# A change to a kernel

A Trainium2 kernel in Tile for eight cores. Each change is traced through the code before it is run; then its result is given, and at the end why.

## The inputs

From the reference program:

~~~python
kernel_name = 'mk_flamingo_gated_d1_seqx_r4_ab5aec'
~~~

The reference program's inputs, by name, type and shape, before any split over the cores:

~~~text
x: bfloat16 [4, 512, 512]
ctx_2048: bfloat16 [4, 1024, 512]
g_xattn: bfloat16 [1]
g_ffn: bfloat16 [1]
L0_xattn_wq: bfloat16 [512, 512]
L0_xattn_bq: bfloat16 [512]
L0_xattn_wkv: bfloat16 [1024, 512]
L0_xattn_bkv: bfloat16 [1024]
L0_xattn_wp: bfloat16 [512, 512]
L0_xattn_bp: bfloat16 [512]
L0_ffn_gate_w: bfloat16 [512, 1536]
L0_ffn_up_w: bfloat16 [512, 1536]
L0_ffn_down_w: bfloat16 [1536, 512]
L0_ffn_gate_scale: bfloat16 [1536]
L0_ffn_up_scale: bfloat16 [1536]
L0_ffn_down_scale: bfloat16 [512]
~~~

## The kernel

This version passes the check below.

~~~python
from contextlib import ExitStack
import concourse.bass as bass
from concourse import mybir
from concourse.libnrt import PhysicalAddress, get_dma_mask_from_physical
from concourse.masks import make_identity
from concourse.replica_groups import logical_to_physical_core_id
FP = mybir.dt.float32
BF = mybir.dt.bfloat16
U16 = mybir.dt.uint16
I32 = mybir.dt.int32
ACT = mybir.ActivationFunctionType
ALU = mybir.AluOpType
AX = mybir.AxisListType
PSUM = bass.MemoryType.PSUM
SUM_LO, SUM_HI = 1e-20, 1e25
MAGIC = 12582912.0
SCALE = 1.0 / (32.0 ** 0.5)
ALL8 = ("core_a", "core_b", "hbm")
BATCH = ("core_a", "core_b")
def input_shard_spec():
    return {
        "x": (BATCH, "hbm", None),
        "ctx_2048": (BATCH, "hbm", None),
        "L0_xattn_wq": ("hbm", None),
        "L0_xattn_bq": ("hbm",),
        "L0_xattn_wp": (ALL8, None),
        "L0_ffn_gate_w": (BATCH, "hbm"),
        "L0_ffn_up_w": (BATCH, "hbm"),
        "L0_ffn_down_w": (None, ALL8),
        "L0_ffn_gate_scale": ("hbm",),
        "L0_ffn_up_scale": ("hbm",),
        "L0_ffn_down_scale": (ALL8,),
    }
def _phys(arm, r):
    return logical_to_physical_core_id(arm.logical - arm.logical % 8 + r, arm.node_id_4)
def _target(arm, r):
    ph = _phys(arm, r)
    pa = PhysicalAddress.from_phys(ph, node_id=arm.node_id_4)
    return dict(
        pid=pa.pnc,
        routing_id=pa.rid,
        dma_engine_mask=get_dma_mask_from_physical(arm.pa.phys, ph),
    )
def _count(arm, src, dst):
    return bin(get_dma_mask_from_physical(_phys(arm, src), _phys(arm, dst))).count("1")
def kernel(tc, ins, outs):
    nc = tc.nc
    out = outs[0]
    V, S, G, T = nc.vector, nc.scalar, nc.gpsimd, nc.tensor
    POOL = mybir.EngineType.Pool
    with ExitStack() as st:
        sb = st.enter_context(tc.tile_pool(name="sb", bufs=1))
        wk = st.enter_context(tc.tile_pool(name="wk", bufs=2))
        pp = st.enter_context(tc.tile_pool(name="pp", bufs=4))
        ps = st.enter_context(tc.tile_pool(name="ps", bufs=1, space=PSUM))
        def s_tile():
            return ps.tile([128, 2, 512], FP, tag="s", bufs=2, name="s")
        def b_tile(dt=FP):
            return ps.tile([128, 512] if dt == FP else [128, 1024], dt, tag="b", bufs=3, name="b")
        ctx_sb = sb.tile([128, 4, 512], BF, name="ctx_sb")
        cv = ins["ctx_2048"].rearrange("a (t p) c -> p (a t) c", p=128)
        x_sb = sb.tile([128, 2, 512], BF, name="x_sb")
        xv = ins["x"].rearrange("a (t p) c -> p (a t) c", p=128)
        wq_sb = sb.tile([128, 2, 512], BF, name="wq_sb")
        wkv_sb = sb.tile([128, 4, 512], BF, name="wkv_sb", tag="wkv_sb")
        S.dma_start(out=ctx_sb[:, 0:2], in_=cv[:, 0:2])
        nc.sync.dma_start(out=x_sb[:, 0], in_=xv[:, 0])
        wqv = ins["L0_xattn_wq"].rearrange("(t p) c -> p t c", p=128)
        nc.sync.dma_start(out=wq_sb[:, 0], in_=wqv[:, 0])
        S.dma_start(out=ctx_sb[:, 2:4], in_=cv[:, 2:4])
        spid = nc.sync.partition_id()
        h256 = (spid % 2) * 256
        wkv = ins["L0_xattn_wkv"]
        bkv = ins["L0_xattn_bkv"]
        bk_sb = sb.tile([128, 2], BF, name="bk_sb")
        bq_sb = sb.tile([128, 2], BF, name="bq_sb")
        bv_b = sb.tile([128, 256], BF, name="bv_b")
        bp_b = sb.tile([128, 512], BF, name="bp_b")
        g_b = sb.tile([128, 2], BF, name="g_b")
        wp_sb = sb.tile([64, 512], BF, name="wp_sb")
        gud = sb.tile([128, 2304], BF, name="gud")
        sc_b = sb.tile([128, 1600], BF, name="sc_b")
        nc.sync.dma_start(out=wkv_sb[:, 0:2], in_=wkv[bass.ds(h256, 256), :].rearrange("(t p) c -> p t c", p=128))
        nc.sync.dma_start(out=bk_sb[:], in_=bkv[bass.ds(h256, 256)].rearrange("(t p) -> p t", p=128))
        nc.sync.dma_start(out=bq_sb[:], in_=ins["L0_xattn_bq"].rearrange("(t p) -> p t", p=128))
        nc.sync.dma_start(out=wq_sb[:, 1], in_=wqv[:, 1])
        nc.sync.dma_start(out=wkv_sb[:, 2:4], in_=wkv[bass.ds(h256 + 512, 256), :].rearrange("(t p) c -> p t c", p=128))
        nc.sync.dma_start(out=x_sb[:, 1], in_=xv[:, 1])
        nc.sync.dma_start(out=gud[:, 0:768], in_=ins["L0_ffn_gate_w"][:, :])
        nc.sync.dma_start(out=gud[:, 768:1536], in_=ins["L0_ffn_up_w"][:, :])
        nc.sync.dma_start(out=sc_b[:, 0:768], in_=ins["L0_ffn_gate_scale"][:].partition_broadcast(128))
        nc.sync.dma_start(out=sc_b[:, 768:1536], in_=ins["L0_ffn_up_scale"][:].partition_broadcast(128))
        nc.sync.dma_start(out=wp_sb[:], in_=ins["L0_xattn_wp"][:, :])
        nc.sync.dma_start(out=gud[:, 1536:2304].rearrange("p (c o) -> p c o", c=12),
                          in_=ins["L0_ffn_down_w"].rearrange("(c p) o -> p c o", p=128))
        nc.sync.dma_start(out=sc_b[:, 1536:1600], in_=ins["L0_ffn_down_scale"][:].partition_broadcast(128))
        nc.sync.dma_start(out=g_b[:, 1:2], in_=ins["g_ffn"][:].partition_broadcast(128))
        nc.sync.dma_start(out=g_b[:, 0:1], in_=ins["g_xattn"][:].partition_broadcast(128))
        nc.sync.dma_start(out=bv_b[:], in_=bkv[bass.ds(h256 + 512, 256)].partition_broadcast(128))
        nc.sync.dma_start(out=bp_b[:], in_=ins["L0_xattn_bp"][:].partition_broadcast(128))
        ms = tc.manual_schedule(engines={mybir.EngineType.PE, mybir.EngineType.Activation, mybir.EngineType.DVE})
        ms.__enter__()
        junk = sb.tile([128, 512], BF, name="junk")
        V.memset(junk[:], 1.0)
        warm = sb.tile([128, 1], FP, name="warm")
        V.memset(warm[:], 0.0)
        S.activation(warm[:], warm[:], ACT.Tanh)
        ident = sb.tile([128, 128], BF, name="ident")
        make_identity(nc, ident[:])
        ones = sb.tile([128, 1], BF, name="ones")
        V.memset(ones[:], 1.0)
        magic = sb.tile([128, 1], FP, name="magic")
        V.memset(magic[:], MAGIC)
        mhalf = sb.tile([128, 1], FP, name="mhalf")
        V.memset(mhalf[:], -0.5)
        tg = sb.tile([128, 2], FP, name="tg")
        bkf = sb.tile([128, 2], FP, name="bkf")
        bqf = sb.tile([128, 2], FP, name="bqf")
        ctxS = sb.tile([128, 4, 512], BF, name="ctxS")
        ctxR = sb.tile([128, 4, 512], BF, name="ctxR")
        xT = [sb.tile([128, 4, 128], BF, name=f"xT{t}") for t in range(2)]
        xR = [sb.tile([128, 4, 128], BF, name=f"xR{t}") for t in range(2)]
        payp = sb.tile([128, 4, 64], BF, name="payp")
        payg = sb.tile([128, 1536], BF, name="payg")
        payd = sb.tile([128, 12, 64], BF, name="payd")
        allp = sb.tile([128, 8, 256], BF, name="allp")
        allg = sb.tile([128, 8, 1536], BF, name="allg")
        alld = sb.tile([128, 8, 768], BF, name="alld")
        oS = [sb.tile([128, 256], BF, name=f"oS{t}") for t in range(2)]
        oR = [sb.tile([128, 256], BF, name=f"oR{t}") for t in range(2)]
        fin = [sb.tile([128, 512], BF, name=f"fin{t}") for t in range(2)]
        land0 = sb.tile([128, 8, 512], BF, name="land0")
        land1 = [sb.tile([128, 8, 256], BF, name=f"land1{t}") for t in range(2)]
        oS2 = [sb.tile([128, 256], BF, name=f"oS2{t}") for t in range(2)]
        oR2 = [sb.tile([128, 256], BF, name=f"oR2{t}") for t in range(2)]
        fin2 = [sb.tile([128, 512], BF, name=f"fin2{t}") for t in range(2)]
        land2 = [sb.tile([128, 8, 512], BF, name=f"land2{t}") for t in range(2)]
        bad1 = sb.tile([1, 16], FP, name="bad1")
        bad8 = sb.tile([1, 8, 16], FP, name="bad8")
        cc = st.enter_context(tc.collective(
            replica_groups=[list(range(8))],
            shared_outs=[ctxR[:], xR[0][:], xR[1][:], allp[:], allg[:], alld[:], oR[0][:], oR[1][:],
                         land0[:], land1[0][:], land1[1][:],
                         bad8[:], oR2[0][:], oR2[1][:], land2[0][:], land2[1][:]],
            sems=16,
        ))
        s_c, s_x0, s_x1, s_wp, s_wg, s_wd, s_o0, s_o1, s_f0, s_f1, s_f2, s_bad, s_p0, s_p1, s_g0, s_g1 = cc.sems
        def pair_send(dst, src, sem):
            for arm in tc.SwitchCoreId([POOL]):
                me = arm.logical % 8
                cc.remote_dma(dst[:], src[:], remote_sem=sem, **_target(arm, me ^ 1))
                cc.wait_inc(sem, _count(arm, me ^ 1, me), acquire=[dst[:]])
        def transpose4(dst, src_blocks, copier):
            n = src_blocks[0].shape[0]
            p = b_tile(BF)
            for k in range(4):
                T.transpose(p[:, k * n:(k + 1) * n], src_blocks[k], ident[:n, :n])
            copier(dst, p[:, 0:4 * n].rearrange("p (k n) -> p k n", k=4))
        def vcopy(o, i):
            V.tensor_copy(o, i)
        def acopy(o, i):
            S.activation(o, i, ACT.Copy)
        def ctx_tile(t):
            transpose4(ctxS[:, :, t * 128:(t + 1) * 128], [ctx_sb[:, t, k * 128:(k + 1) * 128] for k in range(4)], acopy)
        def ln_stats(src, tag):
            stt = wk.tile([128, 6], FP, name=f"st{tag}", tag="bnst")
            V.bn_stats(stt[:], src)
            mv = sb.tile([128, 2], FP, name=f"mv{tag}")
            V.bn_aggr(mv[:], stt[:])
            ve = sb.tile([128, 1], FP, name=f"ve{tag}")
            V.tensor_scalar(ve[:], mv[:, 1:2], 1e-5, None, op0=ALU.add)
            rstd = sb.tile([128, 1], FP, name=f"rstd{tag}")
            G.tensor_tensor(rstd[:], ve[:], mhalf[:], op=ALU.pow)
            return mv[:, 0:1], rstd
        def quant(dst, src, scl, sx, first=None, rest=None):
            rest = rest or V
            n, w = src.shape[0], src.shape[1]
            a = wk.tile([128, 512], FP, name="qa", tag="qa")
            if first is S:
                S.activation(a[:n, :w], src, ACT.Identity, bias=magic[:n], scale=scl)
            else:
                V.tensor_scalar(a[:n, :w], src, scl, MAGIC, op0=ALU.mult, op1=ALU.add)
            b = wk.tile([128, 512], FP, name="qb", tag="qb")
            rest.tensor_scalar(b[:n, :w], a[:n, :w], MAGIC + 127.0, MAGIC - 127.0, op0=ALU.min, op1=ALU.max)
            if sx is None:
                rest.tensor_scalar(dst, b[:n, :w], MAGIC, None, op0=ALU.subtract)
            else:
                rest.tensor_scalar(dst, b[:n, :w], MAGIC, sx, op0=ALU.subtract, op1=ALU.mult)
        xst = {}
        def x_stats(t):
            mean, rstd = ln_stats(x_sb[:, t], f"x{t}")
            xc = wk.tile([128, 512], FP, name="xc", tag="xc")
            V.tensor_scalar(xc[:], x_sb[:, t], mean, None, op0=ALU.subtract)
            am = sb.tile([128, 1], FP, name=f"am{t}")
            V.tensor_reduce(am[:], xc[:], axis=AX.X, op=ALU.max, apply_absolute_value=True)
            xst[t] = rstd, xc, am
        def x_quant(t):
            rstd, xc, am = xst[t]
            sx = sb.tile([128, 1], FP, name=f"sx{t}")
            V.tensor_scalar(sx[:], am[:], rstd[:], 1.0 / 127.0, op0=ALU.mult, op1=ALU.mult)
            V.tensor_scalar(sx[:], sx[:], 1e-8, None, op0=ALU.max)
            iv = sb.tile([128, 1], FP, name=f"iv{t}")
            V.reciprocal(iv[:], sx[:])
            V.tensor_scalar(iv[:], iv[:], rstd[:], None, op0=ALU.mult)
            xd = wk.tile([128, 512], BF, name="xd", tag="xd")
            quant(xd[:], xc[:], iv[:], sx[:])
            xst[t] = xd
        def x_out(t):
            transpose4(xT[t][:], [xst[t][:, k * 128:(k + 1) * 128] for k in range(4)], vcopy)
            pair_send(xR[t], xT[t], (s_x0, s_x1)[t])
        wqT = sb.tile([128, 4, 256], BF, name="wqT")
        wqs, wqi, wqd = [], [], []
        def wq_stats(j):
            am = sb.tile([128, 1], FP, name=f"wam{j}")
            V.tensor_reduce(am[:], wq_sb[:, j], axis=AX.X, op=ALU.max, apply_absolute_value=True)
            sw = sb.tile([128, 1], FP, name=f"wqs{j}")
            V.tensor_scalar(sw[:], am[:], 1.0 / 127.0, 1e-8, op0=ALU.mult, op1=ALU.max)
            iv = sb.tile([128, 1], FP, name=f"wiv{j}")
            V.reciprocal(iv[:], sw[:])
            wqs.append(sw)
            wqi.append(iv)
        def wq_quant(j, rest):
            wd = sb.tile([128, 512], BF, name=f"wd{j}")
            quant(wd[:], wq_sb[:, j], wqi[j][:], None, S, rest)
            wqd.append(wd)
        def wq_out(j):
            transpose4(wqT[:, :, j * 128:(j + 1) * 128], [wqd[j][:, k * 128:(k + 1) * 128] for k in range(4)], vcopy)
        wkvT = sb.tile([128, 4, 512], BF, name="wkvT")
        def wkv_tile(t, copier):
            transpose4(wkvT[:, :, t * 128:(t + 1) * 128], [wkv_sb[:, t, k * 128:(k + 1) * 128] for k in range(4)], copier)
        kT = [sb.tile([128, 1024], BF, name=f"kT{j}") for j in range(2)]
        qT = [sb.tile([128, 4, 128], BF, name=f"qT{j}") for j in range(2)]
        vS = sb.tile([128, 8, 8, 33], BF, name="vS")
        G.memset(vS[:, :, :, 32:33], 1.0)
        def ctx_rhs(half, k):
            return (ctxS, ctxR)[half][:, k, :]
        def k_proj(j, half, act):
            p = b_tile()
            for k in range(4):
                T.matmul(p[:], wkvT[:, k, j * 128:(j + 1) * 128], ctx_rhs(half, k), start=(k == 0), stop=(k == 3))
            o = kT[j][:, half * 512:(half + 1) * 512]
            if act:
                S.activation(o, p[:], ACT.Identity, bias=bkf[:, j:j + 1])
            else:
                V.tensor_scalar(o, p[:], bkf[:, j:j + 1], None, op0=ALU.add)
        def q_proj(j, slot):
            src = (xT[0], xR[0], xR[1], xT[1])[slot]
            p = b_tile()
            for k in range(4):
                T.matmul(p[:, 0:128], wqT[:, k, j * 128:(j + 1) * 128], src[:, k, :], start=(k == 0), stop=(k == 3))
            V.tensor_scalar(qT[j][:, slot, :], p[:, 0:128], wqs[j][:], bqf[:, j:j + 1], op0=ALU.mult, op1=ALU.add)
        def v_proj(kp, act):
            p = b_tile()
            for i in range(2):
                half, kk = kp // 2, (kp % 2) * 2 + i
                for k in range(4):
                    T.matmul(p[:, i * 256:(i + 1) * 256], ctx_rhs(half, k)[:, kk * 128:(kk + 1) * 128], wkvT[:, k, 256:512],
                             start=(k == 0), stop=(k == 3))
            o = vS[:, 2 * kp:2 * kp + 2, :, 0:32]
            i = p[:].rearrange("p (c h d) -> p c h d", c=2, h=8)
            if act:
                S.activation(o, i, ACT.Copy)
            else:
                V.tensor_copy(o, i)
        def prep_exp():
            eb = sb.tile([128, 2304], U16, name="eb")
            em = eb[:].bitcast(BF)
            for lo, hi in ((0, 1536), (1536, 2304)):
                V.tensor_scalar(eb[:, lo:hi], gud[:, lo:hi].bitcast(U16), 0x7F80, None, op0=ALU.bitwise_and)
                V.tensor_scalar(em[:, lo:hi], em[:, lo:hi], 2.0 ** -6, 1.5 * 2.0 ** 20, op0=ALU.max, op1=ALU.mult)
                yield
            xst["em"] = em
        def round_e4m3(E, lo, hi):
            em = xst["em"]
            t1 = wk.tile([128, 768], FP, name="t1", tag="t1")
            E.tensor_tensor(t1[:], gud[:, lo:hi], em[:, lo:hi], op=ALU.add)
            t2 = wk.tile([128, 768], FP, name="t2", tag="t2")
            E.tensor_tensor(t2[:], t1[:], em[:, lo:hi], op=ALU.subtract)
            return t2
        def bcast(dst, src, sem):
            inc = cc.remote_dma_broadcast_einops(dst[:], src, remote_sem=sem, repeat="R p f -> S p R f")
            cc.wait_inc(sem, inc, acquire=[dst[:]])
        def prep_gate_up():
            for E, lo in ((V, 0), (G, 768)):
                t2 = round_e4m3(E, lo, lo + 768)
                E.tensor_tensor(payg[:, lo:lo + 768], t2[:], sc_b[:, lo:lo + 768], op=ALU.mult)
            bcast(allg, payg[:], s_wg)
        def prep_down():
            t2 = round_e4m3(G, 1536, 2304)
            ds2 = sb.tile([128, 64], FP, name="ds2")
            V.tensor_scalar(ds2[:], sc_b[:, 1536:1600], tg[:, 1:2], 0.5, op0=ALU.mult, op1=ALU.mult)
            G.tensor_tensor(payd[:], t2[:].rearrange("p (k i) -> p k i", k=12),
                            ds2[:].unsqueeze(1).broadcast_to([128, 12, 64]), op=ALU.mult)
            bcast(alld, payd[:].rearrange("p k i -> p (k i)"), s_wd)
        def prep_wp():
            am = sb.tile([64, 1], FP, name="wpam")
            V.tensor_reduce(am[:], wp_sb[:], axis=AX.X, op=ALU.max, apply_absolute_value=True)
            sw = sb.tile([64, 1], FP, name="wps")
            V.tensor_scalar(sw[:], am[:], 1.0 / 127.0, 1e-8, op0=ALU.mult, op1=ALU.max)
            iv = sb.tile([64, 1], FP, name="wpiv")
            V.reciprocal(iv[:], sw[:])
            wd = wk.tile([128, 512], BF, name="wd", tag="xd")
            quant(wd[:64], wp_sb[:], iv[:], sw[:])
            yield 0
            transpose4(payp[:], [wd[:64, k * 128:(k + 1) * 128] for k in range(4)], vcopy)
            bcast(allp, payp[:].rearrange("p k n -> p (k n)"), s_wp)
            yield 256
        def gate_w(k, c, base):
            o = base + (c % 6) * 128
            return allg[:, 2 * k + c // 6, o:o + 128]
        def down_w(c, r0, r1):
            return alld[:, r0:r1, c * 64:(c + 1) * 64]
        tiles = [(sl, hp, half) for sl in range(4) for half in range(2) for hp in range(4)]
        s_of, p_of, o_of = {}, {}, {}
        def qk(n):
            sl, hp, half = tiles[n]
            j, r0 = hp // 2, (hp % 2) * 64
            s = s_tile()
            for kk in range(4):
                for hh in range(2):
                    r = r0 + 32 * hh
                    T.matmul(s[:, hh, kk * 128:(kk + 1) * 128],
                             kT[j][r:r + 32, half * 512 + kk * 128: half * 512 + (kk + 1) * 128],
                             qT[j][r:r + 32, sl, :], start=True, stop=True, tile_position=(r, 0))
            s_of[n] = s
        def ex(n):
            p = pp.tile([128, 2, 512], BF, name="p", tag="p")
            S.activation(p[:], s_of.pop(n)[:], ACT.Exp, scale=SCALE)
            p_of[n] = p
        def o_tile():
            return ps.tile([128, 512], FP, tag="o", bufs=1, name="o")
        def o_view(t):
            return t[:, 0:264].rearrange("p (h d) -> p h d", h=8)
        def dummy(t, cols, start=False):
            while cols > 0:
                T.matmul(t[:, 384:512], junk[:, 0:128], junk[:, 128:256], start=start, stop=True, skip_group_check=True)
                cols -= 128
        def scale_rows(dst, op, rc):
            t = wk.tile([128, 256], FP, name="on", tag="on")
            V.tensor_tensor(t[:].rearrange("p (h d) -> p h d", h=8), op[:, :, 0:32],
                            rc[:].unsqueeze(2).broadcast_to([128, 8, 32]), op=ALU.mult)
            V.tensor_tensor(dst, t[:], bv_b[:], op=ALU.add)
        def pv(n):
            sl, hp, half = tiles[n]
            if n % 8 == 0:
                o_of[sl] = o_tile()
            op, p = o_view(o_of[sl]), p_of.pop(n)
            for hh in range(2):
                for kk in range(4):
                    hd = hp * 2 + hh
                    T.matmul(op[:, hd, :], p[:, hh, kk * 128:(kk + 1) * 128], vS[:, half * 4 + kk, hd, :],
                             start=(n % 8 == 0 and hh == 0 and kk == 0), stop=(half == 1 and kk == 3), skip_group_check=True)
        sums = sb.tile([128, 4, 8], FP, name="sums")
        def check_sums():
            ok = sb.tile([128, 32], FP, name="ok")
            fl = sums[:].rearrange("p s h -> p (s h)")
            V.tensor_scalar(ok[:], fl, SUM_LO, None, op0=ALU.is_ge)
            V.scalar_tensor_tensor(ok[:], fl, SUM_HI, ok[:], op0=ALU.is_le, op1=ALU.mult)
            okm = sb.tile([128, 1], FP, name="okm")
            V.tensor_reduce(okm[:], ok[:], axis=AX.X, op=ALU.min)
            bad = sb.tile([128, 1], BF, name="bad")
            V.tensor_scalar(bad[:], okm[:], -1.0, 1.0, op0=ALU.mult, op1=ALU.add)
            pc = o_tile()
            T.matmul(pc[0:1, 0:1], bad[:], ones[:], start=True, stop=True)
            V.memset(bad1[:], 0.0)
            V.tensor_copy(bad1[:, 0:1], pc[0:1, 0:1])
            inc = cc.remote_dma_broadcast_einops(bad8[:], bad1[:], remote_sem=s_bad, repeat="R p f -> S p R f")
            cc.wait_inc(s_bad, inc, acquire=[bad8[:]])
            nbad = sb.tile([1, 1], I32, name="nbad")
            tot = sb.tile([1, 1], FP, name="tot")
            V.tensor_reduce(tot[:], bad8[:], axis=AX.XY, op=ALU.add)
            V.tensor_copy(nbad[:], tot[:])
            return nbad
        def norm(sl, dst):
            op = o_view(o_of[sl])
            V.tensor_copy(sums[:, sl, :], op[:, :, 32])
            rc = wk.tile([128, 8], FP, name="rc", tag="rc")
            V.reciprocal(rc[:], sums[:, sl, :])
            scale_rows(dst, op, rc)
        wr = {}
        def wp_rel():
            gp = G.partition_id()
            wpr = wr[0] = sb.tile([128, 4, 512], BF, name="wpr", tag="wkv_sb")
            hh = (gp % 2) * 128
            src = allp
            for i in range(2):
                for e in range(2):
                    off = (hh + e * 64) if i == 0 else (128 - hh + e * 64)
                    G.tensor_copy(wpr[:, 2 * i + e, :].rearrange("p (r o) -> p r o", r=8), src[:, :, bass.ds(off, 64)])
        def block(t, own, other, dst, tail, v=""):
            am2 = sb.tile([128, 2], FP, name=f"oam2{v or t}")
            V.tensor_reduce(am2[:, 1:2], other[:], axis=AX.X, op=ALU.max, apply_absolute_value=True)
            V.tensor_reduce(am2[:, 0:1], own[:], axis=AX.X, op=ALU.max, apply_absolute_value=True)
            so = sb.tile([128, 1], FP, name=f"so{v or t}")
            V.tensor_tensor(so[:], am2[:, 0:1], am2[:, 1:2], op=ALU.max)
            V.tensor_scalar(so[:], so[:], 1.0 / 127.0, 1e-8, op0=ALU.mult, op1=ALU.max)
            iv = sb.tile([128, 1], FP, name=f"oiv{v or t}")
            V.reciprocal(iv[:], so[:])
            oq = wk.tile([128, 512], BF, name="oq", tag="xd")
            quant(oq[:, 0:256], own[:], iv[:], None)
            quant(oq[:, 256:512], other[:], iv[:], None)
            V.tensor_scalar(so[:], so[:], tg[:, 0:1], None, op0=ALU.mult)
            for _ in range(3):
                yield 0
            oT = sb.tile([128, 4, 128], BF, name=f"oT{v or t}", tag=f"oT{0 if v else t}")
            transpose4(oT[:], [oq[:, k * 128:(k + 1) * 128] for k in range(4)], vcopy)
            yield 512
            yield 0
            p = b_tile()
            for k in range(4):
                T.matmul(p[:], oT[:, k, :], wr[0][:, k, :], start=(k == 0), stop=(k == 3))
                if k == 1:
                    yield 1024
            x1 = sb.tile([128, 512], FP, name=f"x1{v or t}", tag=f"x1{0 if v else t}")
            V.scalar_tensor_tensor(x1[:], p[:], so[:], xb[t][:], op0=ALU.mult, op1=ALU.add)
            mean, rstd = ln_stats(x1[:], f"f{v or t}")
            xn = wk.tile([128, 512], BF, name="xn", tag="xd")
            V.tensor_scalar(xn[:], x1[:], mean, rstd[:], op0=ALU.subtract, op1=ALU.mult)
            yield 1024
            for _ in range(3):
                yield 0
            xnT = sb.tile([128, 4, 128], BF, name=f"xnT{v or t}", tag=f"xnT{0 if v else t}")
            transpose4(xnT[:], [xn[:, k * 128:(k + 1) * 128] for k in range(4)], vcopy)
            yield 512
            yield 0
            fu = sb.tile([128, 12, 128], BF, name=f"fu{v or t}", tag=f"fu{0 if v else t}")
            def act(g, gp, up):
                th = wk.tile([128, 512], FP, name="th", tag="qa")
                S.activation(th[:], gp, ACT.Tanh, scale=0.5)
                tt = wk.tile([128, 512], FP, name="tt", tag="qb")
                V.scalar_tensor_tensor(tt[:], th[:], 1.0, gp, op0=ALU.add, op1=ALU.mult)
                V.tensor_tensor(fu[:, g * 4:(g + 1) * 4, :].rearrange("p c n -> p (c n)"), up, tt[:], op=ALU.mult)
            for g in range(3):
                if tail:
                    s = s_tile()
                    pw = (s[:, 0, :], s[:, 1, :])
                else:
                    pw = (b_tile()[:], b_tile()[:])
                for w, base in ((0, 0), (1, 768)):
                    for c4 in range(4):
                        for k in range(4):
                            T.matmul(pw[w][:, c4 * 128:(c4 + 1) * 128], gate_w(k, g * 4 + c4, base), xnT[:, k, :],
                                     start=(k == 0), stop=(k == 3))
                        if w and c4 == 3:
                            act(g, *pw)
                        yield 512
            p = b_tile()
            nh = 2 if tail else 1
            for h in range(nh):
                cols = slice(h * 512 // nh, (h + 1) * 512 // nh)
                for c in range(12):
                    T.matmul(p[:, cols], fu[:, c, :], down_w(c, h * 8 // nh, (h + 1) * 8 // nh), start=(c == 0), stop=(c == 11))
                    if c < 11:
                        yield 512 // nh
                V.tensor_tensor(dst[:, cols], p[:, cols], x1[:, cols], op=ALU.add)
                yield 1
        def final_send(land, src, sem):
            for arm in tc.SwitchCoreId([POOL]):
                me = arm.logical % 8
                cc.remote_dma(land[:, me, :], src, remote_sem=sem, **_target(arm, 0))
                if me == 0:
                    cc.wait_inc(sem, sum(_count(arm, r, 0) for r in range(8)), acquire=[land[:]])
        def store(land, t, cols):
            with tc.If(spid == 0):
                for hb in range(2):
                    nc.sync.dma_start(out=out.rearrange("b (h q p) c -> q h p b c", h=2, q=2)[t, hb][:, :, cols],
                                      in_=land[:].rearrange("p (b h) c -> h p b c", h=2)[hb])
        own0 = sb.tile([128, 256], BF, name="own0")
        own1 = sb.tile([128, 256], BF, name="own1")
        xb = []
        def run(gens, budget):
            done = 0
            while gens and done < budget:
                c = next(gens[0], None)
                if c is None:
                    gens.pop(0)
                elif c == 0:
                    break
                else:
                    done += c
            return done
        wt = o_tile()
        dummy(wt, 1920, True)
        ctx_tile(0)
        ctx_tile(1)
        x_stats(0)
        wq_stats(0)
        ctx_tile(2)
        ctx_tile(3)
        pair_send(ctxR, ctxS, s_c)
        wq_quant(0, G)
        wkv_tile(0, acopy)
        x_quant(0)
        V.tensor_copy(bkf[:], bk_sb[:])
        V.tensor_copy(bqf[:], bq_sb[:])
        dummy(wt, 512, True)
        k_proj(0, 0, True)
        wkv_tile(1, acopy)
        k_proj(1, 0, True)
        wq_out(0)
        x_out(0)
        dummy(wt, 256, True)
        q_proj(0, 0)
        wq_stats(1)
        wq_quant(1, V)
        qk(0)
        qk(1)
        wkv_tile(2, vcopy)
        wkv_tile(3, vcopy)
        wq_out(1)
        q_proj(1, 0)
        def late_consts():
            S.activation(tg[:], g_b[:], ACT.Tanh)
            for t in range(2):
                b = sb.tile([128, 512], FP, name=f"xb{t}")
                V.scalar_tensor_tensor(b[:], bp_b[:], tg[:, 0:1], x_sb[:, t], op0=ALU.mult, op1=ALU.add)
                xb.append(b)
        def rest():
            yield from prep_wp()
            late_consts()
            prep_down()
            x_stats(1)
            yield 0
            x_quant(1)
            yield 0
            yield 0
            yield 0
            x_out(1)
            yield 512
            for slot in (3, 2):
                for j in range(2):
                    q_proj(j, slot)
                    yield 512
        def first(n):
            if n == 0:
                v_proj(0, False)
            elif n == 1:
                k_proj(0, 1, True)
                v_proj(1, False)
            elif n == 2:
                k_proj(1, 1, True)
                for _ in prep_exp():
                    pass
            elif n == 3:
                v_proj(2, False)
            elif n == 4:
                v_proj(3, False)
            elif n == 5:
                q_proj(0, 1)
                q_proj(1, 1)
                prep_gate_up()
        gens = [rest()]
        for n in range(34):
            if n < 32:
                ex(n)
            if n + 2 < 32:
                qk(n + 2)
            m = n - 2
            if n < 6:
                first(n)
            if m >= 0:
                pv(m)
                if m == 7:
                    norm(0, own0[:])
                if m == 15:
                    norm(1, oS[0][:])
                    pair_send(oR[0], oS[0], s_o0)
                    wp_rel()
                if m == 18:
                    gens.append(block(0, own0, oR[0], fin[0], False))
                if m == 23:
                    norm(2, oS[1][:])
                    pair_send(oR[1], oS[1], s_o1)
                done = run(gens, 1024) if n > 5 else 1024
                if done < 512 and m % 8 != 7:
                    dummy(o_of[tiles[m][0]], 512 - done)
        norm(3, own1[:])
        wt = o_tile()
        last = [block(1, own1, oR[1], fin[1], True)]
        step = 0
        while last:
            c = next(last[0], None)
            if c is None:
                break
            if c == 0:
                if gens:
                    run(gens, 2048)
                else:
                    dummy(wt, 768, True)
            if not gens and not step:
                step = 1
                final_send(land0, fin[0][:], s_f0)
                nbad = check_sums()
                wt = o_tile()
            if c == 1 and step == 1:
                step = 2
                final_send(land1[0], fin[1][:, 0:256], s_f1)
        store(land0, 0, slice(0, 512))
        final_send(land1[1], fin[1][:, 256:512], s_f2)
        store(land1[0], 1, slice(0, 256))
        store(land1[1], 1, slice(256, 512))
        ms.__exit__(None, None, None)
        def exact(sl, dst):
            op = o_view(o_tile())
            for hd in range(8):
                j, r = hd // 4, (hd % 4) * 32
                s = s_tile()
                for half in range(2):
                    T.matmul(s[:, half, :], qT[j][r:r + 32, sl, :], kT[j][r:r + 32, half * 512:(half + 1) * 512],
                             start=True, stop=True, tile_position=(r, 0))
                mx = wk.tile([128, 1], FP, name="mx", tag="mx")
                V.tensor_reduce(mx[:], s[:], axis=AX.XY, op=ALU.max)
                V.tensor_scalar(mx[:], mx[:], -SCALE, None, op0=ALU.mult)
                p = pp.tile([128, 2, 512], BF, name="p", tag="p")
                S.activation(p[:], s[:], ACT.Exp, bias=mx[:], scale=SCALE)
                tp = b_tile(BF)
                for kc in range(8):
                    T.transpose(tp[:, kc * 128:(kc + 1) * 128], p[:, kc // 4, (kc % 4) * 128:(kc % 4 + 1) * 128], ident[:])
                pT = pp.tile([128, 8, 128], BF, name="pT", tag="p")
                V.tensor_copy(pT[:].rearrange("p k q -> p (k q)"), tp[:])
                for kc in range(8):
                    T.matmul(op[:, hd, :], pT[:, kc, :], vS[:, kc, hd, :], start=(kc == 0 and hd == 0), stop=(kc == 7),
                             skip_group_check=True)
            rc = wk.tile([128, 8], FP, name="rc", tag="rc")
            V.reciprocal(rc[:], op[:, :, 32])
            scale_rows(dst, op, rc)
        flag = nc.values_load(nbad[0:1, 0:1], min_val=0, max_val=1024)
        with tc.If(flag > 0):
            exact(1, oS2[0][:])
            pair_send(oR2[0], oS2[0], s_p0)
            exact(2, oS2[1][:])
            pair_send(oR2[1], oS2[1], s_p1)
            exact(0, own0[:])
            exact(3, own1[:])
            for t, own, sem in ((0, own0, s_g0), (1, own1, s_g1)):
                for _ in block(t, own, oR2[t], fin2[t], True, "x"):
                    pass
                final_send(land2[t], fin2[t][:], sem)
                store(land2[t], t, slice(0, 512))
~~~

## The check

Each version is built for the chip and then run in the instruction-level simulator with its race detector on. The run must end, and the outputs must be finite and agree with the reference within bounds. A version can fail by a data race, a semaphore race, a deadlock, NaN or inf, wrong values, a read of memory that it has not written, or a refusal by the build. The simulator fills memory that was never written with NaN and refuses most reads of bytes that still belong to an earlier tile. Tile gives a tile its slot at its first write; tiles of one tag take their slots in the order in which the code first writes them, while other ready work may be reordered; a deadlock over slots is found when the kernel is built.

## Change 1, to the kernel above

~~~diff
--- before.py
+++ after.py
@@ -332,9 +332,9 @@
         def o_view(t):
             return t[:, 0:264].rearrange("p (h d) -> p h d", h=8)
         def dummy(t, cols, start=False):
-            while cols > 0:
-                T.matmul(t[:, 384:512], junk[:, 0:128], junk[:, 128:256], start=start, stop=True, skip_group_check=True)
-                cols -= 128
+            w = 512 if start else 128
+            for _ in range(cols // w):
+                T.matmul(t[:, 512 - w:512], junk[:, 0:128], junk[:, 0:w], start=start, stop=True, skip_group_check=True)
         def scale_rows(dst, op, rc):
             t = wk.tile([128, 256], FP, name="on", tag="on")
             V.tensor_tensor(t[:].rearrange("p (h d) -> p h d", h=8), op[:, :, 0:32],
@@ -480,31 +480,32 @@
                     done += c
             return done
         wt = o_tile()
-        dummy(wt, 1920, True)
+        dummy(wt, 3072, True)
         ctx_tile(0)
         ctx_tile(1)
         x_stats(0)
         wq_stats(0)
+        dummy(wt, 512, True)
         ctx_tile(2)
         ctx_tile(3)
         pair_send(ctxR, ctxS, s_c)
-        wq_quant(0, G)
+        x_quant(0)
+        dummy(wt, 1024, True)
         wkv_tile(0, acopy)
-        x_quant(0)
+        wq_quant(0, V)
+        k_proj(0, 0, True)
+        dummy(wt, 512, True)
+        wkv_tile(1, acopy)
+        x_out(0)
+        wq_out(0)
         V.tensor_copy(bkf[:], bk_sb[:])
         V.tensor_copy(bqf[:], bq_sb[:])
-        dummy(wt, 512, True)
-        k_proj(0, 0, True)
-        wkv_tile(1, acopy)
         k_proj(1, 0, True)
-        wq_out(0)
-        x_out(0)
-        dummy(wt, 256, True)
         q_proj(0, 0)
+        qk(0)
+        qk(1)
         wq_stats(1)
         wq_quant(1, V)
-        qk(0)
-        qk(1)
         wkv_tile(2, vcopy)
         wkv_tile(3, vcopy)
         wq_out(1)
~~~

### Trace

1. The diff, in order.
 - `dummy`: the width becomes `w = 512 if start else 128` and the trip count `cols // w`. It touches the PSUM tag "o" (one slot, one bank) and `junk`.
 - First call: `dummy(wt, 1920, True)` becomes `dummy(wt, 3072, True)`.
 - A new `dummy(wt, 512, True)` after `wq_stats(0)`.
 - `x_quant(0)` moves ahead of `wkv_tile(0, acopy)`. `dummy(wt, 1024, True)` is new there.
 - `wq_quant(0, G)` becomes `wq_quant(0, V)` and moves behind `wkv_tile(0, acopy)`; tags "qa", "qb".
 - `k_proj(0, 0, True)` now follows it directly, then `dummy(wt, 512, True)` and `wkv_tile(1, acopy)`; tag "b", `kT[0]`.
 - `x_out(0)` comes before `wq_out(0)`, and both before the two copies into `bkf` and `bqf`.
 - `k_proj(1, 0, True)` and `q_proj(0, 0)` follow the copies. The old `dummy(wt, 256, True)` goes.
 - `qk(0)`, `qk(1)` move ahead of `wq_stats(1)`, `wq_quant(1, V)`; tag "s".

2. `dummy` with `start=True`: w = 512, so the output is `t[:, 0:512]`, 512 fp32 = 2 KiB, exactly one bank; the Trainium skill's PSUM page limits one matmul output to one bank of 512 fp32. The moving operand `junk[:, 0:512]` is the whole [128, 512] tile, written by `V.memset(junk[:], 1.0)`. Stationary `junk[:, 0:128]` gives 128 output rows. Trips: 3072 → 6, 512 → 1, 1024 → 2, and the tail's 768 → 1. Legal.

3. Does the wider dummy overwrite attention sums, since columns 0:264 of an "o" tile hold them? All `start=True` calls pass `wt`. The first `wt` is last written before the loop, and `pv(0)` takes a fresh `o_tile()`. After the loop `norm(3, own1[:])` reads `o_of[3]` before the new `wt` is first written. `check_sums` writes and reads its own `pc`, then `wt` is made anew. With bufs=1 each of these must wait for the earlier tile's release, in code order. The loop's `dummy(o_of[...], 512 - done)` has `start=False`, so w = 128 and columns 384:512, as before. Closed.

4. Floor against ceiling for `start=False`: the old loop rounded up, `cols // 128` rounds down. With done = 0 it gives 4 trips; with done = 256, 2 trips. If done carries an odd amount, only a filler matmul is lost. No reader takes columns 384:512.

5. `x_quant(0)` early: it reads `xst[0]`, set by `x_stats(0)`, which still precedes it. It writes "qa", "qb" and "xd" slots. `wq_quant(0, V)` needs `wqi[0]`, appended by `wq_stats(0)`, earlier. It calls `quant` with first = S and rest = V; `magic` was set by a memset. V on SBUF operands is legal, and each "qa"/"qb" request has two slots with its readers just behind it. Closed by the order of those lines.

6. `x_out(0)` transposes `xst[0]`, by then the bf16 `xd`. Is `xd` still live? Tag "xd" has bufs=2, and the next request of the tag comes in `prep_wp`, during the loop. The new position shortens its life. `wq_out(0)` reads `wqd[0]`, appended by `wq_quant(0, V)`. Both are fine.

7. Now `k_proj(0, 0, True)`. Its PE operands are `wkvT[:, k, 0:128]`, written by `wkv_tile(0, acopy)` one call above, and `ctxS`, written by all four `ctx_tile` calls. Its evacuation is the `act` branch: `S.activation(o, p[:], ACT.Identity, bias=bkf[:, j:j + 1])`, which reads `bkf[:, 0:1]`.

8. Who writes `bkf` before that read? The allocation is `bkf = sb.tile([128, 2], FP, name="bkf")`, with no memset. The DMA from HBM fills `bk_sb`, another tile. The only writer under this name is `V.tensor_copy(bkf[:], bk_sb[:])`. In the earlier text that line stood before `k_proj(0, 0, True)`. In the changed text the sequence is `k_proj(0, 0, True)`, `dummy`, `wkv_tile(1, acopy)`, `x_out(0)`, `wq_out(0)`, and only then the copy. The read comes first.

9. Could a dependency still put the copy ahead? Dependencies are derived from the order in which code issues accesses: the later copy is a write after a read, so it must follow the activation. PE, Activation and DVE are also under `manual_schedule`, so their listed order stands. There is no earlier write for the activation to wait on, and a tile receives its slot at its first write, which has not happened. The bias therefore comes from bytes never written, NaN in the simulator, or from a tile that has no place yet. Either way it is a read without a writer, on every schedule.

10. Is the same true of `bqf`? Its first reader is `q_proj(0, 0)`, after the copies. `k_proj(1, 0, True)` likewise reads `bkf[:, 1:2]` after them. Those close.

11. `qk(0)` and `qk(1)`: tiles (0,0,0) and (0,1,0), both j = 0. They need `kT[0][:, 0:512]` and `qT[0]` slot 0, written by `k_proj(0, 0, True)` and `q_proj(0, 0)`, both above. The "s" tag has two slots for them, and `ex(0)` frees the first later. `q_proj(0, 0)` needs `wqT` columns 0:128, `xT[0]` and `wqs[0]`, all produced above. Slots do not form a cycle: each "b" tile is evacuated right after its matmuls, with three slots.

12. Weighing: the dummies, the quantisation moves and the early `qk` calls close. One fault remains, and it is certain: the activation in `k_proj(0, 0, True)` takes its bias from `bkf` before that tile has any writer. The forecast is a failure as a read of unwritten memory; a NaN spreading through `kT[0]` into the scores is the less likely form, since the read itself is met first.

Verdict before the run: it reads memory that it has not written, or goes out of bounds (chance of passing: 3 in 100).

### Result

The version read memory that it had not written, or went out of bounds.

~~~text
concourse.bass_interp.WorkerFailure: Worker process crashed during simulation: 1 (exit code 1), 2 (exit code 1), 3 (exit code 1), 4 (exit code 1), 5 (exit code 1), 6 (exit code 1), 7 (exit code 1), 8 (exit code 1)
Worker 1 raised RuntimeError: Attempt to read data for sbuf tensor bkf_160 (id: 25) accessed memory that's uninitialized
(The other workers' errors are in this exception's `raised`, and on stderr.)
~~~

## Trying a fix

Step 8 of the trace already found this fault. The message names sbuf tensor `bkf_160` as uninitialized, raised by worker 1, with all eight workers crashed: the bias `bkf[:, j:j + 1]` in `k_proj(0, 0, True)` is read before `V.tensor_copy(bkf[:], bk_sb[:])`, its only writer.

~~~diff
--- before.py
+++ after.py
@@ -494,4 +494,5 @@
         wkv_tile(0, acopy)
         wq_quant(0, V)
+        V.tensor_copy(bkf[:], bk_sb[:])
         k_proj(0, 0, True)
         dummy(wt, 512, True)
@@ -499,5 +500,4 @@
         x_out(0)
         wq_out(0)
-        V.tensor_copy(bkf[:], bk_sb[:])
         V.tensor_copy(bqf[:], bq_sb[:])
         k_proj(1, 0, True)
~~~

The copy into `bkf` now precedes both readers, `k_proj(0, 0, True)` and `k_proj(1, 0, True)`; `bqf` is still written before `q_proj(0, 0)`. The copy needs only the DMA into `bk_sb`, so no cycle of waits arises, and no tile is added. The remaining risk is a second fault hidden behind the first, in the reordered start or in the 512-column `dummy`; the traced order of tags "b", "o", "qa" and "qb" shows none. Chance of passing: 90 in 100.

The patched version passed the check.

The pass confirms that with the `bkf` copy ahead of `k_proj(0, 0, True)` the read has its writer; the patched version was not run on a chip. The patch cures the fault. The forecast's "both readers" is false: `k_proj(0, 1, True)` and `k_proj(1, 1, True)` read `bkf` too. Given up: that first activation now waits behind the Vector work of `wq_quant(0, V)`. Directly after `x_quant(0)` is another place.

## Why change 1 failed

Dependencies follow the order in which the code makes its accesses, so a later write can only wait behind an earlier read, and nothing makes the read wait for it. The deciding rule is in the stated check, which fails a read of unwritten memory. Before the change, the `bkf` copy stood ahead of `k_proj(0, 0, True)`.

A chip would be harmed too: the Trainium skill's ScalarE page says the bias is applied before the lookup, so leftover SBUF bytes would be added to half of `kT[0]` (not run).

The trace in hindsight. The forecast was right. Step 8 decided it by looking for a writer of `bkf` under that name, and step 9 ruled out that the scheduler could move the copy ahead.
Step 7 has a slip: `wkv_tile(0, acopy)` stands two calls above `k_proj(0, 0, True)`, with `wq_quant(0, V)` between them, not "one call above"; the order it argues from still holds.
The result settles step 9's alternatives: the version was built, the message reports uninitialized memory during simulation, and the run stopped at the read, before any NaN could spread. The patched version keeps every other part of the change and passed, so the check found no fault in the wider `dummy` or in the other moved calls.

To carry over. When calls are moved, list what each helper whose place among the others changes reads inside its body, bias operands included, and check that the write of the bytes it reads still stands earlier in the code.
